# A change to a kernel

A Trainium2 kernel in raw Bass. Each change is traced through the code before it is run; then its result is given, and at the end why.

## The inputs

From the reference program:

~~~python
kernel_name = 'mk_seq_postln_d1_jaxref_r4_cb6094'
_drawn_inputs = setup_inputs
def setup_inputs(seed: int=0):
    np.random.seed(seed)
    _w = jnp.asarray
    def _L0_attn_setup():
        import jax, jax.numpy as jnp
        import numpy as np
        B, T, D = (4, 1024, 256)
        def _rmsnorm(y, w):
            return y * jax.lax.rsqrt(jnp.mean(y * y, axis=-1, keepdims=True) + 1e-06) * w
        key = jax.random.key(seed)
        ks = jax.random.split(key, 6)
        std = np.sqrt(2.0 / D).astype(np.float32)
        return {'x': jax.random.normal(ks[0], (B, T, D), dtype=jnp.float32), 'Wr': jax.random.normal(ks[1], (D, D), dtype=jnp.float32) * std, 'Wk': jax.random.normal(ks[2], (D, D), dtype=jnp.float32) * std, 'Wv': jax.random.normal(ks[3], (D, D), dtype=jnp.float32) * std, 'Wo': jax.random.normal(ks[4], (D, D), dtype=jnp.float32) * std, 'decay': jnp.ones((D,), dtype=jnp.float32) * 0.99, 'ln_w': jnp.ones((D,), dtype=jnp.float32)}
    _L0_attn_in = _L0_attn_setup()
    def _L0_ffn_setup():
        import jax, jax.numpy as jnp
        import numpy as np
        def _binarize(w):
            alpha = jax.lax.stop_gradient(jnp.mean(jnp.abs(w), axis=1, keepdims=True))
            bw = alpha * jnp.sign(w)
            return w + jax.lax.stop_gradient(bw - w)
        key = jax.random.key(seed)
        k1, k2, k3, k4, k5 = jax.random.split(key, 5)
        D, H = (256, 1024)
        x = jax.random.normal(k1, (64, 196, D), dtype=jnp.float32)
        w1 = jax.random.normal(k2, (H, D), dtype=jnp.float32) * 0.02
        b1 = jax.random.normal(k3, (H,), dtype=jnp.float32) * 0.02
        w2 = jax.random.normal(k4, (D, H), dtype=jnp.float32) * 0.02
        b2 = jax.random.normal(k5, (D,), dtype=jnp.float32) * 0.02
        return {'x': x, 'w1': w1, 'b1': b1, 'w2': w2, 'b2': b2}
    _L0_ffn_in = _L0_ffn_setup()
    _d = {'L0_attn_x': _L0_attn_in['x'], 'L0_attn_Wr': _L0_attn_in['Wr'], 'L0_attn_Wk': _L0_attn_in['Wk'], 'L0_attn_Wv': _L0_attn_in['Wv'], 'L0_attn_Wo': _L0_attn_in['Wo'], 'L0_attn_decay': _L0_attn_in['decay'], 'L0_attn_ln_w': _L0_attn_in['ln_w'], 'L0_ffn_w1': _L0_ffn_in['w1'], 'L0_ffn_b1': _L0_ffn_in['b1'], 'L0_ffn_w2': _L0_ffn_in['w2'], 'L0_ffn_b2': _L0_ffn_in['b2']}
    _x0 = _d['L0_attn_x']
    _d['L0_attn_x'] = jax.random.normal(jax.random.fold_in(jax.random.key(seed), 1), (8, 2048, 256), dtype=_x0.dtype)
    del _x0
    return _d
def setup_inputs(seed=0):
    import zlib
    import numpy as np
    out = dict(_drawn_inputs(seed))
    spreads = {'L0_attn_decay': (0.9900000095367432, 0.2), 'L0_attn_ln_w': (1.0, 0.2)}
    factors = {'L0_ffn_b1': 8.0, 'L0_ffn_b2': 2.923}
    for name, (base, spread) in spreads.items():
        noise = np.random.default_rng([zlib.crc32(name.encode()), seed]).standard_normal(out[name].shape)
        drawn = base * np.exp(spread * noise) if base else spread * noise
        out[name] = jnp.asarray(drawn.astype(out[name].dtype))
    for name, factor in factors.items():
        out[name] = (out[name] * factor).astype(out[name].dtype)
    return out
~~~

## The kernel

This version passes the check below. Parts that the changes do not touch are left out, as marked.

~~~python
import concourse.bass as bass
from concourse import mybir
from contextlib import ExitStack
P = 128
def postln_layer_kernel(nc, x, Wr, Wk, Wv, Wo, decay, ln_w, w1, b1, w2, b2, out):
    fp32, fp16, bf16 = mybir.dt.float32, mybir.dt.float16, mybir.dt.bfloat16
    ALU, ACT, AX = mybir.AluOpType, mybir.ActivationFunctionType, mybir.AxisListType
    B, T, D = x.shape
    H = w1.shape[0]
    CH = 512
    CPB = T // CH
    NCH = B * CPB
    TT = CH // P
    DC = D // P
    HC = H // P
# ... lines 16 to 22 left out
    CLIP_SCALE, LOG_CLIP = 1e-10, 23.025850929940457
    CLIP_DEC = 1e-7
    x_v = x.rearrange("b (c tt p) d -> (b c) p tt d", c=CPB, p=P)
    out_v = out.rearrange("b (c tt p) d -> (b c) p tt d", c=CPB, p=P)
    ctx = ExitStack()
    with ctx:
        def sb(name, shape, dt=fp32):
            return ctx.enter_context(nc.sbuf_tensor(name, shape, dt))
        def sem(name):
            return ctx.enter_context(nc.semaphore(name))
        ident = sb("ident", [P, P])
# ... lines 34 to 36 left out
        ones_16 = sb("ones_16", [P, P], bf16)
        proj_hi = sb("proj_hi", [P, 3, DC, D], fp16)
        proj_lo = sb("proj_lo", [P, 3, DC, D], fp16)
        wo_hi = sb("wo_hi", [P, DC, D], fp16)
        wo_lo = sb("wo_lo", [P, DC, D], fp16)
        wo_inv = sb("wo_inv", [P, 1])
# ... lines 43 to 49 stand in the diff
        fold = sb("fold", [P, TT, P // TT])
        quarter = sb("quarter", [P, TT, TT])
        y_part = sb("y_part", [P, TT, TT])
        ms_all = sb("ms_all", [P, TT, TT])
        x_sq = sb("x_sq", [P, TT, D], bf16)
        hid_scale = sb("hid_scale", [P, 1])
        decay_f = sb("decay_f", [P, DC, CH])
        clip_g = sb("clip_g", [P, DC, T])
        w_inv = sb("w_inv", [P, 3])
        proj_in = sb("proj_in", [P, 3, DC, D])
        wo_in = sb("wo_in", [P, DC, D])
        w1_in = sb("w1_in", [P, HC, D])
        w2_in = sb("w2_in", [P, DC, H])
# ... lines 63 to 70 stand in the diff
        lnw_scl = sb("lnw_scl", [P, DC])
        alpha1 = sb("alpha1", [P, HC])
        alpha2 = sb("alpha2", [P, DC])
        hid_bound = sb("hid_bound", [P, 2, HC])
        x_in = [sb(f"x_in{n}", [P, TT, D]) for n in range(CPB)]
        x_scl = sb("x_scl", [P, CPB, 5])
# ... lines 77 to 79 left out
        x_hi, x_lo = x_t[:, 0], x_t[:, 1]
        r_tanh = sb("r_tanh", [P, DC, CH])
        k_sb = sb("k_sb", [P, DC, CH])
        kvg = sb("kvg", [P, DC, CH])
        state = [sb(f"state{n}", [P, DC, CH]) for n in range(2)]
        y = sb("y", [P, DC, CH])
        y_hi = sb("y_hi", [P, DC, CH], fp16)
        y_lo = sb("y_lo", [P, DC, CH], fp16)
        bounds = sb("bounds", [P, DC + 1])
# ... lines 89 to 92 left out
        y_sq = sb("y_sq", [P, DC, CH])
        y_sqs = sb("y_sqs", [P, CH])
# ... lines 95 to 104 left out
        res = [sb(f"res{n}", [P, TT, D]) for n in range(CPB)]
        x1_st = sb("x1_st", [P, 2, TT, D], fp16)
        x1_t = sb("x1_t", [P, 2, TT, DC, P], fp16)
        x1_hi, x1_lo = x1_t[:, 0], x1_t[:, 1]
        hid = sb("hid", [P, HC, CH])
        hid_hi = sb("hid_hi", [P, HC, CH], fp16)
        hid_lo = sb("hid_lo", [P, HC, CH], fp16)
# ... lines 112 to 124 left out
        ps_o = ctx.enter_context(nc.psum_tensor("ps_o", [P, 2, CH], fp32))
        ps_f = ctx.enter_context(nc.psum_tensor("ps_f", [P, 2, CH], fp32))
        ps_r = ctx.enter_context(nc.psum_tensor("ps_r", [P, 3, CH], fp32))
        ps_s = ctx.enter_context(nc.psum_tensor("ps_s", [P, CH], fp32))
        f1_bank = [ps_f[:, 0, :], ps_f[:, 1, :], ps_r[:, 2, :]]
        NF = len(f1_bank)
        proj_bank = [ps_o[:, 0, :], ps_o[:, 1, :], ps_f[:, 0, :]]
# ... lines 132 to 148 stand in the diff
        s_sgn, s_sgn2, s_ready = sem("sgn_s"), sem("sgn2_s"), sem("weights_ready_s")
        s_w1T, s_w2T = sem("w1T_s"), sem("w2T_s")
        s_winv, s_wscl, s_proj_hi, s_alpha = sem("winv_s"), sem("wscl_s"), sem("proj_hi_s"), sem("alpha_s")
        s_clip, s_exp = sem("clip_s"), sem("exp_s")
        s_lnw, s_wo_hi = sem("lnw_s"), sem("wo_hi_s")
        s_passed = [sem("passed_pool_s"), sem("passed_dve_s")]
        s_x_in = [sem(f"x_in_s{n}") for n in range(CPB)]
        s_xscl, s_xun = sem("xscl_s"), sem("xun_s")
        s_xtmp = sem("xtmp_s")
        s_tx, s_xh, s_xl, s_xt = sem("tx_s"), sem("xh_s"), sem("xl_s"), sem("xt_s")
        s_proj, s_r, s_kg, s_kvg = sem("proj_s"), sem("r_s"), sem("kg_s"), sem("kvg_s")
        s_scan, s_y, s_ysq, s_ysqs = sem("scan_s"), sem("y_s"), sem("ysq_s"), sem("ysqs_s")
        s_yq, s_yq2, s_yscl, s_yinv2, s_yh, s_yl = (sem(n) for n in (
            "yq_s", "yq2_s", "yscl_s", "yinv2_s", "yh_s", "yl_s"))
        s_bounds, s_xbounds = sem("bounds_s"), sem("xbounds_s")
        s_sums, s_root = sem("sums_s"), sem("root_s")
        s_fold, s_ypart, s_msall = sem("fold_s"), sem("ypart_s"), sem("msall_s")
        s_o, s_ms, s_rms, s_u = sem("o_s"), sem("ms_s"), sem("rms_s"), sem("u_s")
        s_ust, s_umv, s_uve, s_urstd = sem("ust_s"), sem("umv_s"), sem("uve_s"), sem("urstd_s")
        s_x1, s_t1, s_x1h, s_x1l, s_x1t = sem("x1_s"), sem("t1_s"), sem("x1h_s"), sem("x1l_s"), sem("x1t_s")
        s_hh_odd = sem("hh_odd_s")
        s_issued = sem("issued_s")
        s_f1, s_gelu, s_hh, s_hl = sem("f1_s"), sem("gelu_s"), sem("hh_s"), sem("hl_s")
        s_f2, s_zmul, s_x1b, s_zadd = sem("f2_s"), sem("zmul_s"), sem("x1b_s"), sem("zadd_s")
        s_diag, s_arow = sem("diag_s"), sem("arow_s")
        s_hidden, s_hread, s_row = sem("hidden_s"), sem("hidden_read_s"), sem("alpha2_row_s")
        s_xsq, s_xroot = sem("xsq_s"), sem("xroot_s")
        s_zst, s_zmv, s_zve, s_zrstd, s_zout = sem("zst_s"), sem("zmv_s"), sem("zve_s"), sem("zrstd_s"), sem("zout_s")
        s_zlast = sem("zlast_s")
        s_uneg, s_ushift = sem("uneg_s"), sem("ushift_s")
        s_zneg, s_zshift = sem("zneg_s"), sem("zshift_s")
        s_stored = [sem(f"stored_s{n}") for n in range(CPB)]
        def stand_alone(eng):
            eng.sem_inc(s_passed[eng is nc.vector], 1)
        def steps_of(eng, prologue, step):
            prologue()
            with eng.Fori(0, B - 1) as b:
                for j in range(CPB):
                    step(b * CPB + j, b, j, NCH)
            for j in range(CPB):
                step((B - 1) * CPB + j, B - 1, j, CPB - j)
# ... lines 190 to 193 left out
        def tile_groups(left):
            n = HC // 2 if left > 2 else 1
            return [slice(h, h + n) for h in range(0, HC, n)]
        POOL_TILES = [[2, 3], [1, 3, 5, 6]]
        ACT_TILES = [[h for h in range(HC) if h not in tiles] for tiles in POOL_TILES]
        pairs = [slice(h, h + 2) for h in range(0, HC, 2)]
        block = ctx.enter_context(nc.Block())
        @block.sync
# ... lines 202 to 213 stand in the diff
            load(1, 0, 1)
            sp.dma_start(wo_in[:, :, :], Wo.rearrange("(c p) d -> p c d", p=P)).then_inc(s_wo_in, 16)
# ... lines 216 to 223 stand in the diff
            sp.wait_ge(s_sgn, 1)
            sp.dma_start(w1T[:, :, :, :].rearrange("p hc dc t -> p (hc dc) t"),
                         w1_sgn[:, :, :].rearrange("p hc d -> p (hc d)"), transpose=True).then_inc(s_w1T, 16)
            sp.wait_ge(s_sgn2, 1)
            sp.dma_start(w2T[:, :, :, :].rearrange("p dc hc t -> p (dc hc) t"),
                         w2_sgn[:, :, :].rearrange("p dc h -> p (dc h)"), transpose=True).then_inc(s_w2T, 16)
            def transpose(dst, src):
                return sp.dma_start(dst[:, :, :, :, :].rearrange("p s tt dc t -> p (s tt dc) t"),
                                    src[:, :, :, :].rearrange("p s tt d -> p (s tt d)"), transpose=True)
            def step(i, b, j, left):
                if left > 4:
                    sp.wait_ge(s_u, TT * i + TT)
                    load(i + 4, b + 1, j)
                if left > 2:
                    sp.wait_ge(s_x1l, i + 2)
                    sp.wait_ge(s_f1, HC * i + HC)
                    sp.sem_inc(s_issued, 1)
                    transpose(x1_t, x1_st).then_inc(s_x1t, 16)
                if left > 3:
                    sp.wait_ge(s_xl, i + 4)
                    sp.wait_ge(s_proj, 6 * i + 18)
                    sp.sem_inc(s_issued, 1)
                    transpose(x_t, x_st).then_inc(s_xt, 16)
                if left == 1:
                    for part in (slice(0, 2), slice(2, 3), slice(3, TT)):
                        if part.stop <= TT // 2:
                            sp.wait_ge(s_zout, TT * i + TT + part.stop)
                        else:
                            sp.wait_ge(s_zlast, part.stop - TT // 2)
                        sp.dma_start(out_v[i][:, part], res[j][:, part, :]).then_inc(s_stored[j], 16)
            steps_of(sp, lambda: None, step)
            for n in range(CPB):
                sp.wait_ge(s_stored[n], 16 + 16 * B + (32 if n == CPB - 1 else 0))
        @block.tensor
        def _(pe):
            def transposes(dst, src, c, tts=range(TT)):
                for tt in tts:
                    for dc in range(DC):
                        last = nc.tensor.transpose(banks(dst)[:, tt, dc * P:(dc + 1) * P],
                                                   src[:, tt, dc * P:(dc + 1) * P], ident[:, :])
                return last
            def TX(c, b, j, first=False, slot=0):
                if not first:
                    pe.wait_ge(s_kg, DC * c)
                    pe.wait_ge(s_kvg, DC * c)
                pe.wait_ge(s_x_in[j], 16 * b + 16)
                transposes(x_bank[slot][:, 0:DC, :], x_in[j], c).then_inc(s_tx, 1)
            def R(c, first, looped=True, ecs=range(DC), slot=0, ms=range(3)):
# ... lines 272 to 278 stand in the diff
                            pe.wait_ge(s_kg, DC * c + ec)
                        if m == 1 and (ec or slot):
                            pe.wait_ge(s_kvg, DC * c + ec)
                        if m == 2 and (ec or not first):
                            pe.wait_ge(s_r, DC * c + ec)
# ... lines 284 to 293 stand in the diff
                                n += 1
                        last.then_inc(s_proj, 1)
            def sum_rows(c):
                pe.wait_ge(s_ypart, c + 1)
                nc.tensor.matmul(ps_sums, fold[:, :, :].rearrange("p q t -> p (q t)"),
                                 y_part[:, :, :].rearrange("p tt q -> p (tt q)"), start=True,
                                 stop=True).then_inc(s_sums, 1)
            def O(c, k, last_chunk=False):
# ... lines 302 to 308 left out
                elif k == 1:
# ... lines 310 to 329 left out
            def T1(c, j, first):
                if not first:
                    pe.wait_ge(s_gelu, HC * c)
                for tt in range(TT):
                    pe.wait_ge(s_x1, TT * c + tt + 1)
                    last = transposes(ps_f[:, :, :], res[j], c, (tt,))
                last.then_inc(s_t1, 1)
            def F1(c, left, tiles=range(HC), moved=False, gates=2, sums_of=None):
                if moved:
                    pe.wait_ge(s_x1t, 16 * c + 16)
                pe.wait_ge(s_x1h, c + 1)
                pe.wait_ge(s_x1l, c + 1)
                for hc in tiles:
# ... lines 343 to 352 left out
                    for dc in range(DC):
                        for n, xx in enumerate((x1_hi, x1_lo)):
# ... lines 355 to 361 left out
            def idle_products(bank, n):
                for _ in range(n):
                    nc.tensor.transpose(bank[:, 0:P], ident[:, :], ident[:, :])
            def sum_xbound(c):
                pe.wait_ge(s_xsq, c + 1)
                nc.tensor.matmul(ps_bounds[:, DC:DC + 1], ones_16[:, :], bounds_16[:, DC:DC + 1], start=True,
                                 stop=True).then_inc(s_xbounds, 1)
            def sum_bounds(c, left):
                pe.wait_ge(s_ysq, 2 * c + 2)
                n = DC
                if left > 4:
                    pe.wait_ge(s_xsq, c + 3)
# ... lines 374 to 426 left out
            def proj_transposes(n):
                pe.wait_ge(s_proj_in[n], 16)
                for dc in range(DC):
                    for ec in range(DC):
                        last = nc.tensor.transpose(proj_bank[n][:, dc * D + ec * P:dc * D + (ec + 1) * P],
                                                   proj_in[:, n, ec, dc * P:(dc + 1) * P], ident[:, :])
                last.then_inc(s_setup_pe, 1)
            def wo_transposes():
                pe.wait_ge(s_wo_in, 16)
                for dc in range(DC):
                    for ec in range(DC):
                        last = nc.tensor.transpose(ps_f[:, 1, dc * D + ec * P:dc * D + (ec + 1) * P],
# ... lines 439 to 449 stand in the diff
                proj_transposes(1)
                pe.wait_ge(s_wscl, 1)
                sum_wmax(ps_wmax[:, 1:2], 1, 1, 2)
                proj_transposes(2)
                idle_products(ps_f[:, 1, :], TT)
                R(0, True, looped=False, ecs=(0,), ms=(0,))
                pe.wait_ge(s_wscl, 2)
                sum_wmax(ps_wmax[:, 2:3], 2, 1, 3)
                R(0, True, looped=False, ecs=(0,), ms=(1,))
                R(0, True, looped=False, ecs=(0,), ms=(2,))
# ... lines 460 to 464 left out
                R(0, True, looped=False, ecs=(1,))
                R(1, False, looped=False, ecs=(0,), slot=1)
                sum_bounds(0, NCH)
                pe.wait_ge(s_setup_v, 2)
                TX(2, 0, 2, True, slot=2)
                R(1, False, looped=False, ecs=(1,), slot=1)
                O(0, 0)
                R(2, False, looped=False, ecs=(0,), slot=2)
                idle_products(ps_f[:, 1, :], 6)
                R(2, False, looped=False, ecs=(1,), slot=2, ms=range(2))
                T1(0, 0, True)
                R(2, False, looped=False, ecs=(1,), slot=2, ms=(2,))
# ... lines 477 to 485 left out
                idle_products(ps_s, 8)
# ... lines 487 to 489 left out
            def step(i, b, j, left):
# ... lines 491 to 493 left out
                elif left > 1:
                    F2(i, left, [((0, 2), range(0, HC))] + odd[:1])
                    T1(i + 1, (j + 1) % CPB, False)
# ... lines 497 to 512 left out
                elif left > 1:
# ... lines 514 to 516 left out
        def _(act):
            def xh(c, j, slot=0):
                act.wait_ge(s_tx, c + 1)
                act.wait_ge(s_xscl, c + 1)
                nc.scalar.activation(flat(x_split[slot][0]), banks(x_bank[slot][:, 0:DC, :]), ACT.Copy,
                                     scale=x_scl[:, j, 0:1]).then_inc(s_xh, 1)
            def r_gates(c, j, ecs=range(DC)):
                act.wait_ge(s_xun, c + 1)
                for ec in ecs:
                    act.wait_ge(s_proj, 6 * c + 3 * ec + 3)
                    nc.scalar.activation(r_tanh[:, ec, :], ps_r[:, 2, :], ACT.Tanh,
                                         scale=x_scl[:, j, 4:5]).then_inc(s_r, 1)
            def ysq(c, ecs=range(DC), y=y):
                for ec in ecs:
                    act.wait_ge(s_y, 2 * c + ec + 1)
                    nc.scalar.activation(y_sq[:, ec, :], y[:, ec, :], ACT.Square,
                                         accum_out=bounds[:, ec:ec + 1]).then_inc(s_ysq, 1)
# ... lines 534 to 536 left out
            def xh_rows(c, j):
                act.wait_ge(s_xscl, c + 1)
                act.wait_ge(s_xt, 16 * c - 32)
                nc.scalar.activation(x_st[:, 0], x_in[j][:, :, :], ACT.Copy,
                                     scale=x_scl[:, j, 0:1]).then_inc(s_xh, 1)
            def x1h_rows(c, j):
                act.wait_ge(s_x1, TT * c + TT)
                act.wait_ge(s_x1t, 16 * c)
                nc.scalar.activation(x1_st[:, 0], res[j][:, :, :], ACT.Copy, scale=X1S).then_inc(s_x1h, 1)
            def x1h(c, nth):
                act.wait_ge(s_t1, nth)
                nc.scalar.activation(flat(x1_hi), banks(ps_f[:, :, :]), ACT.Copy, scale=X1S).then_inc(s_x1h, 1)
            def gelu(c, tiles=range(HC)):
                for hc in tiles:
                    act.wait_ge(s_f1, HC * c + hc + 1)
# ... lines 552 to 563 stand in the diff
            def norm1(c, b, j):
                act.wait_ge(s_ushift, c)
                act.wait_ge(s_stored[j], 16 * b + 16)
                for tt in range(TT):
                    nc.scalar.activation(res[j][:, tt, :], u[:, tt, :], ACT.Identity, bias=u_shift[:, tt:tt + 1],
                                         scale=u_rstd[:, tt:tt + 1]).then_inc(s_x1, 1)
            def store(c, j):
                act.wait_ge(s_zout, TT * c + 2 * TT)
                act.sem_inc(s_issued, 1)
                act.dma_start(out_v[c], res[j][:, :, :]).then_inc(s_stored[j], 16)
            def norm2(c, j, last=False):
                act.wait_ge(s_zshift, c + 1)
                for tt in range(TT // 2 if last else TT):
                    nc.scalar.activation(res[j][:, tt, :], res[j][:, tt, :], ACT.Identity,
                                         bias=z_shift[:, tt:tt + 1], scale=z_rstd[:, tt:tt + 1]).then_inc(s_zout, 1)
            def hh(c, part):
# ... lines 580 to 603 stand in the diff
            def wo_split_hi():
                act.wait_ge(s_setup_pe, 4)
                act.wait_ge(s_lnw, 1)
                for dc in range(DC):
                    nc.scalar.activation(wo_hi[:, dc, :], ps_f[:, 1, dc * D:(dc + 1) * D], ACT.Copy,
                                         scale=lnw_scl[:, dc:dc + 1]).then_inc(s_wo_hi, 1)
# ... lines 610 to 612 left out
            def alphas1():
                act.wait_ge(s_w1_in, 16)
                for hc in range(HC):
                    nc.scalar.activation(w1_in[:, hc, :], w1_in[:, hc, :], ACT.Abs,
                                         accum_out=alpha1[:, hc:hc + 1]).then_inc(s_alpha, 1)
            def alphas2():
                act.wait_ge(s_w2_in, 16)
                for dc in range(DC):
                    nc.scalar.activation(w2_in[:, dc, :], w2_in[:, dc, :], ACT.Abs,
                                         accum_out=alpha2[:, dc:dc + 1]).then_inc(s_alpha, 1)
            def take_alpha2_row():
                act.wait_ge(s_arow, 1)
# ... lines 625 to 633 stand in the diff
                xsq(1, 0, 1)
                r_gates(0, 0, (0,))
                clip_table(2)
                xh(1, 1, slot=1)
                signs(w1_in, w1_sgn, s_w1_in, s_sgn)
                xsq(2, 0, 2)
# ... lines 640 to 646 left out
                clip_table(3)
# ... lines 648 to 652 left out
                xsq(3, 0, 3, looped=True)
# ... lines 654 to 675 left out
            def second_part(i, b, j, left):
                hh(i, tile_groups(left)[1])
                r_gates(i + 2, (j + 2) % CPB, (0,))
                norm1(i + 1, b + (j + 1) // CPB, (j + 1) % CPB)
                x1h_rows(i + 1, (j + 1) % CPB)
                r_gates(i + 2, (j + 2) % CPB, (1,))
                if left > 3:
                    xh_rows(i + 3, (j + 3) % CPB)
            def step(i, b, j, left):
                if left > 2:
                    ysq(i + 2, (0,))
                    if left > 4:
                        xsq(i + 4, b + 1, j, looped=True)
                    ysq(i + 2, (1,))
                if left > 3:
# ... lines 691 to 695 left out
                    second_part(i + 1, b + (j + 1) // CPB, (j + 1) % CPB, left - 1)
                    norm2(i, j)
                elif left > 1:
# ... lines 699 to 702 left out
                    for part in tile_groups(left - 1):
                        if part.start > 3 or left == 2:
                            gelu(i + 1, range(part.start, part.stop))
                        if part.start in ACT_TILES[left == 2]:
                            hh(i + 1, part)
                if left == 3:
                    norm1(i + 2, b + (j + 2) // CPB, (j + 2) % CPB)
# ... lines 710 to 716 left out
        def _(dve):
            def xl(c, j, slot=0):
                dve.wait_ge(s_xh, c + 1)
                nc.vector.scalar_tensor_tensor(out=flat(x_split[slot][1]), in0=banks(x_bank[slot][:, 0:DC, :]),
                                               scalar=x_scl[:, j, 0:1], in1=flat(x_split[slot][0]), op0=ALU.mult,
                                               op1=ALU.subtract).then_inc(s_xl, 1)
# ... lines 723 to 735 left out
            def kvs(c, j, ec, between=None):
                dve.wait_ge(s_xun, c + 1)
                dve.wait_ge(s_proj, 6 * c + 3 * ec + 1)
                nc.vector.scalar_tensor_tensor(out=k_sb[:, ec, :], in0=ps_r[:, 0, :], scalar=x_scl[:, j, 2:3],
                                               in1=clip_g[:, ec, j * CH:(j + 1) * CH], op0=ALU.mult,
# ... lines 741 to 743 left out
                dve.wait_ge(s_proj, 6 * c + 3 * ec + 2)
                dve.wait_ge(s_kg, DC * c + ec + 1)
                nc.vector.scalar_tensor_tensor(out=kvg[:, ec, :], in0=ps_r[:, 1, :], scalar=x_scl[:, j, 3:4],
                                               in1=k_sb[:, ec, :], op0=ALU.mult,
                                               op1=ALU.mult).then_inc(s_kvg, 1)
            def scans(c, j, ec, y=y):
                dve.wait_ge(s_kvg, DC * c + ec + 1)
                dve.wait_ge(s_r, DC * c + ec + 1)
                first = state[(j + 1) % 2][:, ec, CH - 1:CH] if j % CPB else 0.0
                nc.vector.tensor_tensor_scan(state[j % 2][:, ec, :], decay_f[:, ec, :], kvg[:, ec, :], first,
                                             ALU.mult, ALU.add).then_inc(s_scan, 1)
                dve.wait_ge(s_scan, 2 * c + ec + 1)
                nc.vector.scalar_tensor_tensor(out=y[:, ec, :], in0=r_tanh[:, ec, :], scalar=1.0,
                                               in1=state[j % 2][:, ec, :], op0=ALU.add,
# ... lines 758 to 775 left out
            def residual1(c, j, src=o_tok, first=False):
                dve.wait_ge(s_rms, c + 1)
                if not first:
                    dve.wait_ge(s_x1, TT * c)
                for tt in range(TT):
                    if tt % 2 == 0:
                        dve.wait_ge(s_o, 2 * c + tt // 2 + 1)
                    nc.vector.scalar_tensor_tensor(out=u[:, tt, :], in0=src[:, tt, :], scalar=rms[:, tt:tt + 1],
                                                   in1=x_in[j][:, tt, :], op0=ALU.mult,
# ... lines 785 to 793 left out
            def norm1(c, b, j):
                dve.wait_ge(s_urstd, c + 1)
                dve.wait_ge(s_stored[j], 16 * b + 16)
# ... lines 797 to 799 left out
            def xl_rows(c, j):
                dve.wait_ge(s_xh, c + 1)
                nc.vector.scalar_tensor_tensor(out=x_st[:, 1], in0=x_in[j][:, :, :], scalar=x_scl[:, j, 0:1],
                                               in1=x_st[:, 0], op0=ALU.mult, op1=ALU.subtract).then_inc(s_xl, 1)
# ... lines 804 to 807 left out
            def x1l(c):
                dve.wait_ge(s_x1h, c + 1)
                nc.vector.scalar_tensor_tensor(out=flat(x1_lo), in0=banks(ps_f[:, :, :]), scalar=X1S,
                                               in1=flat(x1_hi), op0=ALU.mult,
                                               op1=ALU.subtract).then_inc(s_x1l, 1)
            def hl(c, part, tail=None, first=False):
                if first:
                    dve.wait_ge(s_hh, part.stop)
                elif tail is None:
                    dve.wait_ge(s_hh, HC * c + (HC // 2 if part.stop <= HC // 2 else HC))
                elif part.start in POOL_TILES[tail]:
                    dve.wait_ge(s_hh_odd,  len(POOL_TILES[0]) * tail + POOL_TILES[tail].index(part.start) + 1)
                else:
                    dve.wait_ge(s_hh, HC * (NCH - 2) + len(ACT_TILES[0]) * tail +
                                ACT_TILES[tail].index(part.start) + 1)
                nc.vector.scalar_tensor_tensor(out=hid_lo[:, part, :], in0=hid[:, part, :], scalar=hid_scale[:, :],
                                               in1=hid_hi[:, part, :], op0=ALU.mult,
                                               op1=ALU.subtract).then_inc(s_hl, part.stop - part.start)
# ... lines 826 to 830 left out
            def zadd(c, j):
                dve.wait_ge(s_zmul, 2 * c + 2)
                dve.wait_ge(s_x1b, 16 * c + 16)
                nc.vector.tensor_tensor(res[j][:, :, :], z_t[:, :, :], res[j][:, :, :], ALU.add).then_inc(s_zadd, 1)
            def z_last(c, j):
                dve.wait_ge(s_x1b, 16 * c + 16)
                dve.wait_ge(s_zneg, c)
                for tts in ((0, 1), (2,), (3,)):
# ... lines 839 to 842 left out
                    for tt in tts:
                        dve.wait_ge(s_zmul, 2 * c + tt + 1)
                        nc.vector.tensor_tensor(res[j][:, tt, :], z_t[:, tt, :], res[j][:, tt, :],
                                                ALU.add).then_inc(s_zadd, 1)
                    for tt in tts:
                        dve.wait_ge(s_zadd, c + tt + 2)
# ... lines 849 to 859 left out
            def zstats(c, j, apart=False):
                dve.wait_ge(s_zadd, c + 2)
# ... lines 862 to 869 left out
            chain = sem("dve_setup_chain")
# ... lines 871 to 875 left out
            def proj_maximum(n):
                dve.wait_ge(s_proj_in[n], 16)
                nc.vector.tensor_reduce(w_max[:, n:n + 1], proj_in[:, n], AX.XY, ALU.max,
                                        apply_absolute_value=True).then_inc(s_wmax, 1)
# ... lines 880 to 883 left out
            def proj_split_lo(n):
                dve.wait_ge(s_proj_hi, n + 1)
                nc.vector.scalar_tensor_tensor(out=proj_lo[:, n].rearrange("p c e -> p (c e)"), in0=proj_bank[n],
                                               scalar=w_scl[:, n:n + 1],
                                               in1=proj_hi[:, n].rearrange("p c e -> p (c e)"), op0=ALU.mult,
                                               op1=ALU.subtract).then_inc(s_setup_ev, 1)
            dve.wait_ge(s_ident, 1)
            nc.vector.tensor_reduce(quarters[:, :], ident[:, :].rearrange("p (q t) -> p q t", q=TT), AX.X,
                                    ALU.add).then_inc(s_fold, 1)
            dve.wait_ge(s_fold, 1)
            nc.vector.tensor_scalar(quarter[:, :, :], quarters[:, :].rearrange("p (o q) -> p o q", o=1).to_broadcast(
# ... lines 895 to 924 stand in the diff
                                        apply_absolute_value=True).then_inc(s_wmax, 1)
            def wo_scale():
                dve.wait_ge(s_wsum, 4)
                link(nc.vector.tensor_scalar_max(w_max[:, 3:5], ps_womax, TINY_ROOT))
                link(nc.vector.tensor_scalar(w_max[:, 3:4], w_max[:, 3:4], w_max[:, 4:5], 1.0 / TOP, ALU.mult,
# ... lines 930 to 932 left out
                nc.vector.tensor_scalar(lnw_scl[:, :], lnw_c[:, :], w_scl[:, 3:4], None, ALU.mult).then_inc(s_lnw, 1)
            def wo_split_lo():
                dve.wait_ge(s_wo_hi, DC)
                for dc in range(DC):
                    last = nc.vector.scalar_tensor_tensor(out=wo_lo[:, dc, :], in0=ps_f[:, 1, dc * D:(dc + 1) * D],
                                                          scalar=lnw_scl[:, dc:dc + 1], in1=wo_hi[:, dc, :],
                                                          op0=ALU.mult, op1=ALU.subtract)
# ... lines 940 to 946 stand in the diff
                nc.vector.tensor_reduce(w_max[:, 5:6], hid_bound[:, 1, :], AX.X, ALU.max).then_inc(s_wmax, 1)
                nc.vector.tensor_scalar_mul(f1_scale[:, :], alpha1[:, :], 1.0 / (D * X1S)).then_inc(s_ready, 1)
            def hidden_scale():
                dve.wait_ge(s_wsum, 5)
                nc.vector.tensor_scalar_max(w_max[:, 5:6], ps_wmax[:, 5:6], TINY).then_inc(s_hread, 1)
# ... lines 952 to 957 left out
            def prologue():
# ... lines 959 to 961 left out
                wo_maxima()
                scans(0, 0, 0)
                xl(1, 1, slot=1)
                kvs(0, 0, 1)
                wo_scale()
# ... lines 967 to 972 stand in the diff
                block_sums(0)
                yl(0)
                xl(2, 2, slot=2)
                mean_sq(0)
                kvs(1, 1, 1)
                residual1(0, 0, first=True)
# ... lines 979 to 991 left out
                hl(0, pairs[0], first=True)
# ... lines 993 to 996 left out
                hl(0, pairs[1], first=True)
                hl(0, pairs[2], first=True)
                x1l_rows(1, 1)
                hl(0, pairs[3], first=True)
                scans(2, 2, 1)
                dve.wait_ge(s_row, TT // 2)
            def first_part(i, b, j, left):
                parts = tile_groups(left)
                if left == 2:
                    for part in parts[:2]:
                        hl(i, part, 0)
                residual1(i + 1, (j + 1) % CPB, o_tok if left > 2 else o_last)
                if left > 2:
                    ustats(i + 1)
                    kvs(i + 2, (j + 2) % CPB, 0, between=lambda: hl(i, pairs[0]))
                    for part in pairs[1:]:
                        hl(i, part)
                    x1l_rows(i + 1, (j + 1) % CPB)
                    scans(i + 2, (j + 2) % CPB, 0)
                    kvs(i + 2, (j + 2) % CPB, 1)
                    scans(i + 2, (j + 2) % CPB, 1)
                else:
                    ustats(i + 1)
                    for part in parts[2:]:
                        hl(i, part, 0)
                    zstats(i - 1, (j - 1) % CPB)
                    x1l(i + 1)
            def step(i, b, j, left):
                if left > 3:
                    xl_rows(i + 3, (j + 3) % CPB)
# ... lines 1027 to 1041 left out
                elif left == 1:
                    z_last(i, j)
                    norm2_last_half(i, j)
                if left > 2:
                    first_part(i + 1, b + (j + 1) // CPB, (j + 1) % CPB, left - 1)
                if left == 2:
                    for part in tile_groups(left - 1):
                        hl(i + 1, part, 1)
            steps_of(dve, prologue, step)
        @block.gpsimd
        def _(pool):
# ... lines 1053 to 1061 left out
            def x1b(c, j):
                pool.wait_ge(s_x1l, c + 1)
                pool.wait_ge(s_zadd, c + 1)
                pool.sem_inc(s_issued, 1)
# ... lines 1066 to 1076 left out
            def diagonal():
                pool.wait_ge(s_hidden, 1)
                for dc in range(DC):
                    last = nc.gpsimd.tensor_scalar(diag[:, dc, :], ident[:, :], alpha2[:, dc:dc + 1], 1.0, ALU.mult,
# ... lines 1081 to 1100 left out
            def hh_odd(c, part):
                pool.wait_ge(s_gelu, HC * c + part.stop)
                nc.gpsimd.tensor_scalar(hid_hi[:, part, :], hid[:, part, :], hid_scale[:, :], 1.0, ALU.mult,
                                        ALU.mult).then_inc(s_hh_odd, 1)
            def root_z(c):
                pool.wait_ge(s_zmv, TT * c + TT)
                pool.wait_ge(s_zout, TT * c + TT)
# ... lines 1108 to 1115 left out
            def root_z_half(c, half):
                cols = slice(2 * half, 2 * half + 2)
                pool.wait_ge(s_zmv, TT * c + 2 * half + 2)
                pool.wait_ge(s_zout, TT * c + TT)
# ... lines 1120 to 1131 left out
            nc.gpsimd.memset(ident[:, :], 0.0).then_inc(s_zeroed, 1)
# ... lines 1133 to 1140 left out
            nc.gpsimd.affine_select(out=ident[:, :], in_=ident[:, :], compare_op=ALU.not_equal, fill=1.0, base=0,
                                    pattern=[[-1, P]], channel_multiplier=1).then_inc(s_ident, 1)
            nc.gpsimd.memset(log_clip[:, :], LOG_CLIP)
            nc.gpsimd.iota(steps[:, :], [[1, T]], base=0, channel_multiplier=0,
                           allow_small_or_imprecise_dtypes=True).then_inc(s_const, 1)
            pool.wait_ge(s_const, 1)
            pool.wait_ge(s_fold, 2)
# ... lines 1148 to 1154 stand in the diff
            unscales(0, 0)
            def prologue():
                scales(1, 1)
                unscales(1, 1)
                ysqs(0)
                y_scale(0)
# ... lines 1161 to 1172 left out
                pool.wait_ge(s_b2_in, 16)
                x1b(0, 0)
                root_u(1, True)
            def step(i, b, j, left):
                if left == 2:
                    x1b(i + 1, (j + 1) % CPB)
# ... lines 1179 to 1184 left out
                if left in (2, 3):
                    for h in POOL_TILES[left == 2]:
                        hh_odd(i + 1, slice(h, h + 1))
# ... lines 1188 to 1190 left out
                if left == 3:
                    root_u(i + 2, True)
                    x1b(i + 1, (j + 1) % CPB)
# ... lines 1194 to 1198 left out
                if left > 3:
                    root_u(i + 2, True)
                    x1b(i + 1, (j + 1) % CPB)
# ... lines 1202 to 1223 left out
~~~

## The check

Each version is built for the chip and then run in the instruction-level simulator with its race detector on. The run must end, and the outputs must be finite and agree with the reference within bounds. A version can fail by a data race, a semaphore race, a deadlock, NaN or inf, wrong values, a read of memory that it has not written, or a refusal by the build. The simulator fills memory that was never written with NaN and refuses most reads of bytes that still belong to an earlier tile.

## Change 1, to the kernel above

~~~diff
--- before.py
+++ after.py
@@ -43,7 +43,6 @@
         w1T = sb("w1T", [P, HC, DC, P], fp16)
         w2T = sb("w2T", [P, DC, HC, P], fp16)
         f1_scale = sb("f1_scale", [P, HC])
-        b1c = sb("b1c", [P, HC])
         b2_row = sb("b2_row", [P, TT, D])
         alpha2_row = sb("alpha2_row", [P, TT // 2, D])
         diag = sb("diag", [P, DC, P])
@@ -63,8 +62,11 @@
         w1_sgn = sb("w1_sgn", [P, HC, D], fp16)
         w2_sgn = sb("w2_sgn", [P, DC, H], fp16)
         steps = sb("steps", [P, T])
-        lnw_c = sb("lnw_c", [P, DC])
-        dec_c = sb("dec_c", [P, 3, DC])
+        rows = sb("rows", [2 * DC + HC, P])
+        rows_c = sb("rows_c", [P, 2 * DC + HC])
+        lnw_c = rows_c[:, DC:2 * DC]
+        b1c = rows_c[:, 2 * DC:2 * DC + HC]
+        dec_c = sb("dec_c", [P, 2, DC])
         log_clip = sb("log_clip", [P, 1])
         w_max = sb("w_max", [P, 6])
         w_scl = sb("w_scl", [P, 6])
@@ -132,17 +134,18 @@
         o_tok = ps_o[:, :, :].rearrange("p a (b d) -> p (a b) d", d=D)
         z_bank = [t[:, n, 0:D] for t in (ps_o, ps_r) for n in range(2)]
         o_last = ps_r[:, 0:2, :].rearrange("p a (b d) -> p (a b) d", d=D)
-        x_bank, x_split = [ps_r, ps_o, ps_f], [(x_hi, x_lo), (x1_hi, x1_lo), (x_hi, x_lo)]
+        x_bank, x_split = [ps_r[:, 1:3, :], ps_o, ps_f], [(x_hi, x_lo), (x1_hi, x1_lo), (x_hi, x_lo)]
         ps_sums = ps_s[:, 0:TT * TT]
         ps_bounds = ps_s[:, TT * TT:TT * TT + DC + 1]
         bounds_16 = bounds[:, :].bitcast(bf16)[:, 1::2]
         ps_wmax = ps_s[:, TT * TT + DC + 1:TT * TT + DC + 7]
+        ps_rows = ps_s[:, P // 2:P // 2 + 2 * DC + HC]
         ps_womax = ps_f[:, 0, 0:2]
         ps_arow = ps_s[:, CH - D:CH]
         w_max_16 = w_max[:, :].bitcast(bf16)[:, 1::2]
         s_proj_in = [sem(f"proj_in_s{n}") for n in range(3)]
         s_wo_in, s_w1_in, s_w2_in = (sem(n) for n in ("wo_in_s", "w1_in_s", "w2_in_s"))
-        s_decay_in, s_lnw_in, s_b1_in, s_b2_in = (sem(n) for n in ("decay_in_s", "lnw_in_s", "b1_in_s", "b2_in_s"))
+        s_rows_in, s_rows_t, s_rows, s_b2_in = (sem(n) for n in ("rows_in_s", "rows_t_s", "rows_s", "b2_in_s"))
         s_zeroed, s_ident, s_const = sem("zeroed_s"), sem("ident_s"), sem("const_s")
         s_wmax, s_wsum = sem("wmax_s"), sem("wsum_s")
         s_setup_pe, s_setup_ev, s_setup_v, s_setup_a = (sem(n) for n in ("setup_pe", "setup_ev", "setup_v", "setup_a"))
@@ -202,12 +205,6 @@
         def _(sp):
             def load(c, b, j):
                 sp.dma_start(x_in[j][:, :, :], x_v[c]).then_inc(s_x_in[j], 16)
-            for n in range(CPB):
-                sp.sem_inc(s_stored[n], 16)
-            sp.sem_inc(s_zout, TT)
-            sp.sem_inc(s_xt, 16)
-            sp.sem_inc(s_x1t, 16)
-            sp.sem_inc(s_zadd, 1)
             load(0, 0, 0)
             for n, w in enumerate((Wk, Wv, Wr)):
                 sp.dma_start(proj_in[:, n], w.rearrange("(c p) d -> p c d", p=P)).then_inc(s_proj_in[n], 16)
@@ -216,8 +213,12 @@
             sp.dma_start(w1_in[:, :, :], w1.rearrange("(c p) d -> p c d", p=P)).then_inc(s_w1_in, 16)
             sp.dma_start(w2_in[:, :, :], w2.rearrange("(c p) h -> p c h", p=P)).then_inc(s_w2_in, 16)
             load(2, 0, 2)
-            sp.dma_start(b1c[:, :], b1.rearrange("(c p) -> p c", p=P),
-                         allow_slow_non_contiguous=True).then_inc(s_b1_in, 16)
+            for n in range(CPB):
+                sp.sem_inc(s_stored[n], 16)
+            sp.sem_inc(s_zout, TT)
+            sp.sem_inc(s_xt, 16)
+            sp.sem_inc(s_x1t, 16)
+            sp.sem_inc(s_zadd, 1)
             sp.dma_start(b2_row[:, :, :], b2.rearrange("(o n d) -> o n d", o=1, n=1).to_broadcast(
                 [P, TT, D])).then_inc(s_b2_in, 16)
             load(3, 0, 3)
@@ -272,7 +273,8 @@
                 if looped:
                     pe.wait_ge(s_xt, 16 * c - 16)
                 pe.wait_ge(s_xh, c + 1)
-                pe.wait_ge(s_xl, c + 1)
+                if not first:
+                    pe.wait_ge(s_xl, c + 1)
                 for ec in ecs:
                     for m in ms:
                         if m == 0 and (ec or slot):
@@ -284,10 +286,16 @@
                         if m == 2 and not ec and looped:
                             pe.wait_ge(s_gelu, HC * c - 2 * HC + 6)
                         if first and not ec:
-                            pe.wait_ge(s_setup_ev, m + 1)
+                            pe.wait_ge(s_proj_hi, m + 1)
+                            if m:
+                                pe.wait_ge(s_xl, c + 1)
                         n = 0
                         for w, xx in ((proj_hi, x_split[slot][0]), (proj_hi, x_split[slot][1]),
                                       (proj_lo, x_split[slot][0])):
+                            if first and not ec and not m and n == DC:
+                                pe.wait_ge(s_xl, c + 1)
+                            if first and not ec and n == 2 * DC:
+                                pe.wait_ge(s_setup_ev, m + 1)
                             for dc in range(DC):
                                 last = nc.tensor.matmul(ps_r[:, m, :], w[:, m, dc, ec * P:(ec + 1) * P],
                                                         xx[:, :, dc, :], start=(n == 0), stop=(n == 3 * DC - 1))
@@ -439,11 +447,14 @@
                                                    wo_in[:, ec, dc * P:(dc + 1) * P], ident[:, :])
                 last.then_inc(s_setup_pe, 1)
             def prologue():
+                n = 2 * DC + HC
                 pe.wait_ge(s_ident, 1)
+                pe.wait_ge(s_rows_in, 48)
+                nc.tensor.transpose(ps_rows, rows[:, :], ident[0:n, 0:n]).then_inc(s_rows_t, 1)
                 pe.wait_ge(s_x_in[0], 16)
-                transposes(x_bank[0][:, 0:DC, :], x_in[0], 0, (0, 1))
+                transposes(x_bank[0][:, 0:DC, :], x_in[0], 0, (0, 1, 2))
                 sum_xbound(0)
-                transposes(x_bank[0][:, 0:DC, :], x_in[0], 0, (2, 3)).then_inc(s_tx, 1)
+                transposes(x_bank[0][:, 0:DC, :], x_in[0], 0, (3,)).then_inc(s_tx, 1)
                 proj_transposes(0)
                 pe.wait_ge(s_xtmp, 1)
                 sum_wmax(ps_wmax[:, 0:1], 0, 1, 1)
@@ -552,12 +563,12 @@
                     nc.scalar.activation(hid[:, hc, :], f1_bank[hc % NF], ACT.Gelu,
                                          bias=b1c[:, hc:hc + 1],
                                          scale=f1_scale[:, hc:hc + 1]).then_inc(s_gelu, 1)
-            def xsq(c, b, j, first=False, looped=False):
+            def xsq(c, b, j, looped=False):
                 act.wait_ge(s_x_in[j], 16 * b + 16)
                 if looped:
                     act.wait_ge(s_xbounds, 2)
                     act.wait_ge(s_bounds, c - 2)
-                elif not first:
+                else:
                     act.wait_ge(s_xbounds, c)
                 nc.scalar.activation(x_sq[:, :, :], x_in[j][:, :, :], ACT.Square,
                                      accum_out=bounds[:, DC:DC + 1]).then_inc(s_xsq, 1)
@@ -580,24 +591,22 @@
                 act.wait_ge(s_gelu, HC * c + part.stop)
                 nc.scalar.activation(hid_hi[:, part, :], hid[:, part, :], ACT.Copy,
                                      scale=hid_scale[:, :]).then_inc(s_hh, part.stop - part.start)
-            act.dma_start(dec_c[:, 0, :], decay.rearrange("(c p) -> p c", p=P),
-                          allow_slow_non_contiguous=True).then_inc(s_decay_in, 16)
-            act.dma_start(lnw_c[:, :], ln_w.rearrange("(c p) -> p c", p=P),
-                          allow_slow_non_contiguous=True).then_inc(s_lnw_in, 16)
-            act.wait_ge(s_decay_in, 16)
-            nc.scalar.activation(dec_c[:, 1, :], dec_c[:, 0, :], ACT.Sigmoid).then_inc(s_setup_a, 1)
+            for row, w in ((0, decay), (DC, ln_w), (2 * DC, b1)):
+                n = HC if row == 2 * DC else DC
+                act.dma_start(rows[row:row + n, :], w.rearrange("(c p) -> c p", p=P)).then_inc(s_rows_in, 16)
+            act.wait_ge(s_rows_t, 1)
+            nc.scalar.activation(dec_c[:, 0, :], ps_rows[:, 0:DC], ACT.Sigmoid).then_inc(s_setup_a, 1)
             act.wait_ge(s_setup_v, 1)
-            nc.scalar.activation(dec_c[:, 2, :], dec_c[:, 1, :], ACT.Ln).then_inc(s_setup_a, 1)
+            nc.scalar.activation(dec_c[:, 1, :], dec_c[:, 0, :], ACT.Ln).then_inc(s_setup_a, 1)
             act.wait_ge(s_const, 1)
             nc.scalar.activation(warm[:, :], ones_col[:, :], ACT.Exp)
-            xsq(0, 0, 0, first=True)
             def proj_split_hi(n):
                 act.wait_ge(s_setup_pe, n + 1)
                 act.wait_ge(s_wscl, n + 1)
                 nc.scalar.activation(proj_hi[:, n].rearrange("p c e -> p (c e)"), proj_bank[n], ACT.Copy,
                                      scale=w_scl[:, n:n + 1]).then_inc(s_proj_hi, 1)
             def clip_table(n):
-                act.wait_ge(s_clip, DC)
+                act.wait_ge(s_clip, DC * n + DC)
                 for dc in range(DC):
                     part = clip_g[:, dc, n * CH:(n + 1) * CH]
                     nc.scalar.activation(part, part, ACT.Exp, bias=log_clip[:, :]).then_inc(s_exp, 1)
@@ -625,9 +634,9 @@
                 for n in range(TT // 2):
                     nc.scalar.activation(alpha2_row[:, n, :], ps_arow, ACT.Copy).then_inc(s_row, 1)
             def prologue():
-                clip_table(0)
                 xh(0, 0)
                 proj_split_hi(0)
+                clip_table(0)
                 proj_split_hi(1)
                 clip_table(1)
                 proj_split_hi(2)
@@ -895,30 +904,40 @@
                 [P, TT, TT]), 1.0 / D, None, ALU.mult)
             nc.vector.tensor_reduce(fold[:, 0, :], ident[:, :].rearrange("p (q t) -> p t q", q=TT), AX.X,
                                     ALU.add).then_inc(s_fold, 1)
-            dve.wait_ge(s_decay_in, 16)
+            def clip_logs(n):
+                dve.wait_ge(s_const, 1)
+                dve.wait_ge(s_setup_a, 2)
+                part = slice(n * CH, (n + 1) * CH)
+                for dc in range(DC):
+                    nc.vector.tensor_scalar(clip_g[:, dc, part], steps[:, part], dec_c[:, 1, dc:dc + 1], -LOG_CLIP,
+                                            ALU.mult, ALU.min).then_inc(s_clip, 1)
+            dve.wait_ge(s_rows_t, 1)
+            nc.vector.tensor_copy(rows_c[:, :], ps_rows).then_inc(s_rows, 1)
             dve.wait_ge(s_setup_a, 1)
-            nc.vector.tensor_scalar_max(dec_c[:, 1, :], dec_c[:, 1, :], CLIP_DEC).then_inc(s_setup_v, 1)
-            dve.wait_ge(s_const, 1)
-            dve.wait_ge(s_setup_a, 2)
-            for dc in range(DC):
-                nc.vector.tensor_scalar(clip_g[:, dc, :], steps[:, :], dec_c[:, 2, dc:dc + 1], -LOG_CLIP, ALU.mult,
-                                        ALU.min).then_inc(s_clip, 1)
+            nc.vector.tensor_scalar_max(dec_c[:, 0, :], dec_c[:, 0, :], CLIP_DEC).then_inc(s_setup_v, 1)
+            dve.wait_ge(s_x_in[0], 16)
+            nc.vector.scalar_tensor_tensor(out=x_sq[:, :, :], in0=x_in[0][:, :, :], scalar=1.0, in1=x_in[0][:, :, :],
+                                           op0=ALU.mult, op1=ALU.mult,
+                                           accum_out=bounds[:, DC:DC + 1]).then_inc(s_xsq, 1)
+            proj_maximum(0)
             take_xbound(0, 0)
-            proj_maximum(0)
+            clip_logs(0)
             proj_scale(0)
             proj_maximum(1)
             xl(0, 0)
             proj_scale(1)
             proj_split_lo(0)
             proj_maximum(2)
+            clip_logs(1)
             proj_split_lo(1)
             proj_scale(2)
             dve.wait_ge(s_wscl, 3)
             nc.vector.tensor_scalar_mul(w_inv[:, 2:3], w_inv[:, 2:3], 0.5).then_inc(s_winv, 1)
+            clip_logs(2)
             proj_split_lo(2)
             def wo_maxima():
                 dve.wait_ge(s_wo_in, 16)
-                dve.wait_ge(s_lnw_in, 16)
+                dve.wait_ge(s_rows, 1)
                 nc.vector.tensor_reduce(w_max[:, 3:4], wo_in[:, :, :], AX.XY, ALU.max,
                                         apply_absolute_value=True).then_inc(s_wmax, 1)
                 nc.vector.tensor_reduce(w_max[:, 4:5], lnw_c[:, :], AX.X, ALU.max,
@@ -940,7 +959,7 @@
                 last.then_inc(s_setup_v, 1)
             def hidden_bound():
                 dve.wait_ge(s_alpha, HC)
-                dve.wait_ge(s_b1_in, 16)
+                dve.wait_ge(s_rows, 1)
                 link(nc.vector.scalar_tensor_tensor(out=hid_bound[:, 0, :], in0=b1c[:, :], scalar=-1.0,
                                                     in1=b1c[:, :], op0=ALU.mult, op1=ALU.max))
                 link(nc.vector.tensor_tensor(hid_bound[:, 1, :], hid_bound[:, 0, :], alpha1[:, :], ALU.add))
@@ -967,6 +986,7 @@
                 scans(0, 0, 1)
                 wo_split_lo()
                 take_bounds(0, 2)
+                clip_logs(3)
                 dve.wait_ge(s_exp, 2 * DC)
                 kvs(1, 1, 0)
                 scans(1, 1, 0, y_second)
@@ -1148,7 +1168,7 @@
             nc.gpsimd.tensor_copy(fold[:, 1:TT, :], fold[:, 0:1, :].to_broadcast([P, TT - 1, P // TT]))
             pool.wait_ge(s_setup_v, 1)
             for dc in range(DC):
-                nc.gpsimd.tensor_scalar(decay_f[:, dc, :], steps[:, 0:CH], 0.0, dec_c[:, 1, dc:dc + 1],
+                nc.gpsimd.tensor_scalar(decay_f[:, dc, :], steps[:, 0:CH], 0.0, dec_c[:, 0, dc:dc + 1],
                                         ALU.mult, ALU.add)
             scales(0, 0)
             pool.wait_ge(s_winv, 1)
~~~

### Trace

1. Hunks in order.
- `b1c` buffer removed. New `rows` [12,128] and `rows_c` [128,12]; `lnw_c`=cols 2:4, `b1c`=cols 4:12; `dec_c` shrinks to [P,2,DC]. (DC=2, HC=8, TT=4, CPB=4.)
- `x_bank[0]` becomes `ps_r[:, 1:3, :]`.
- `ps_rows` = `ps_s[:, 64:76]`, same bank as `ps_bounds` (16:19) and `ps_wmax` (19:25).
- Semaphores `s_rows_in`, `s_rows_t`, `s_rows` replace the decay, lnw and b1 ones.
- SP: priming `sem_inc`s move after `load(2,0,2)`; b1 DMA removed.
- PE `R`: for `first`, the `s_xl` and `s_setup_ev` waits move inside; `s_proj_hi` wait added.
- PE prologue: transpose of `rows`; x transposes split 3+1.
- ACT `xsq` loses `first`.
- ACT: three row DMAs on `s_rows_in`; Sigmoid reads `ps_rows[:, 0:DC]`; first `xsq` removed.
- `clip_table` waits `s_clip >= 2n+2`; `clip_table(0)` moves later.
- DVE: `clip_logs(n)`, copy `ps_rows` to `rows_c`, x² with accumulator, reordering.
- `wo_maxima`, `hidden_bound` wait `s_rows`; `clip_logs(3)` added.
- Pool reads `dec_c[:, 0]`.

2. Row loads. The DMAs write rows 0:2, 2:4, 4:12, disjoint and covering all 12. Each adds 16. The only waiter is `pe.wait_ge(s_rows_in, 48)`, the full total, so no partial count can meet it. A DMA destination starting at partition 2 or 4 is a dim-0 slice with contiguous 512-byte rows.

3. The transpose. Input [12,128] fp32 from partition 0, identity `ident[0:12,0:12]`, output [128,12] fp32 inside one bank. `ident` is covered by `pe.wait_ge(s_ident, 1)`. Column c holds row c: decay 0:2, ln_w 2:4, b1 4:12, matching the views, and element (p,c) equals `w[c*128+p]` as before.

4. Readers of `ps_rows`. Are the two readers ordered?
- ACT: `act.wait_ge(s_rows_t, 1)` then Sigmoid reading `ps_rows[:, 0:DC]`, incrementing `s_setup_a`.
- DVE: `dve.wait_ge(s_rows_t, 1)` then `tensor_copy(rows_c, ps_rows)`, incrementing `s_rows`.
- DVE waits `s_setup_a >= 1` only after the copy. ACT has no wait on `s_rows` before the Sigmoid.
Both are released by the same increment and read bank `ps_s`, columns 64:66 in common, on all 128 partitions. The Trainium skill, PSUM — Partial Sum Buffer, states that any two engines on one bank and quadrant at once collide, a ScalarE read with a VectorE read included, and that colliding readers mostly get wrong data. No printed line orders them: an unordered bank conflict.

5. Next PE write to that bank. `sum_xbound(0)` writes `ps_bounds[:, 2:3]` after `pe.wait_ge(s_xsq, 1)`. `s_xsq` is now incremented by the DVE x² instruction. That instruction follows the copy on DVE and follows `dve.wait_ge(s_setup_a, 1)`, so the Sigmoid is complete. The PE does not wait on the copy's own `s_rows`; the copy sits two instructions earlier in the DVE FIFO, with `tensor_scalar_max` between. The matmul's `start=True` clears written-bits, not data. This pair rests on DVE order.

6. `dec_c` chain. Sigmoid writes `dec_c[:,0]` (`s_setup_a`=1); DVE max waits 1, increments `s_setup_v`=1; Ln waits `s_setup_v >= 1`, writes `dec_c[:,1]` (`s_setup_a`=2). `clip_logs` waits `s_setup_a >= 2`. Pool waits `s_setup_v >= 1` and reads `dec_c[:,0]`, the clipped sigmoid, alongside Ln's read. Every read has its writer behind a wait.

7. Clip counts. `clip_logs(n)` adds 2 each, in order 0,1,2,3, giving 2,4,6,8; `clip_table(n)` waits 2,4,6,8. Can a cycle form?
- `clip_table(0)` follows `proj_split_hi(0)`, needing `s_wscl >= 1` from `proj_scale(0)`; `clip_logs(0)` precedes it on DVE.
- `clip_table(1)` needs `clip_logs(1)`, after `proj_split_lo(0)` (needs `s_proj_hi >= 1`, earlier on ACT) and `proj_maximum(2)`.
- `clip_table(2)` follows `r_gates(0,0,(0,))`; `clip_logs(2)` precedes `proj_split_lo(2)`, and needs only `s_wscl >= 3`.
- `clip_logs(3)` follows `take_bounds(0, 2)`; ACT's `clip_table(3)` follows `xsq(2,0,2)` and lines 640 to 646. Whether `take_bounds` needs ACT work placed after `clip_table(3)` is in lines left out.
No cycle appears in the printed lines.

8. `s_wmax` and `s_wsum`. `proj_maximum(0)` now precedes `take_xbound(0,0)`; it needs only the Wk load. PE's `sum_wmax(...,0,1,1)` still follows `pe.wait_ge(s_xtmp, 1)`. The bodies of `take_xbound` and `sum_wmax` are left out.

9. `R` for chunk 0, ec=0. x transposes sit in `ps_r` banks 1 and 2, read by `xh` (ACT) then `xl` (DVE, after `s_xh`).
- m=0 writes bank 0, which `xl` no longer reads. n=0,1 use `proj_hi`, `x_hi`: `s_proj_hi >= 1`, `s_xh >= 1`. At n=2, `s_xl >= 1` before `x_lo`. At n=4, `s_setup_ev >= 1` before `proj_lo`.
- m=1 writes bank 1, m=2 bank 2: `if m: pe.wait_ge(s_xl, c + 1)` precedes both.
- ec=1 with `first`: no `s_xl` wait, but PE already passed it.
- `s_setup_ev >= m+1` matches `proj_split_lo(m)`.
The relocation of `x_bank[0]` is what permits the later wait; this hunk holds. `TX` with slot 0 waits `s_kg` and `s_kvg`, while bank 2 is read by `r_gates`; any such call is in lines left out, and the loop uses DMA transposes.

10. DVE x². It writes `x_sq` (bf16) and `bounds[:, 2:3]` after `s_x_in[0] >= 16`. Both inputs start at partition 0. The next writer, ACT `xsq(1,0,1)`, waits `s_xbounds >= 1`, from the matmul that waited `s_xsq >= 1`. `s_xsq` counts: DVE 1, then ACT 2, 3, ordered through that chain.

11. Moved priming increments. They run on SP before `load(3,0,3)` and before the transposes that add to `s_xt`, `s_x1t`. SP has no wait before them, so no deadlock. The first real increments of `s_zout`, `s_zadd`, `s_stored` come from work far downstream; they are ordered behind the priming only if that work depends on later SP DMAs, which the `w1T` transpose (issued after, needed by F1) provides. `norm1(0)` waits `s_stored[0] >= 16`, met only by the priming.

12. `rows_c` readers. `wo_maxima` and `hidden_bound` wait `s_rows >= 1`; `wo_scale` follows on DVE. ACT `gelu` reads `b1c` and `f1_scale`; the latter is written at the end of `hidden_bound`, after the `s_rows` wait, so whatever guards `f1_scale` also covers `b1c`.

13. Weighing. Counts, values and first writes close. The open item is step 4: the ACT Sigmoid and the DVE copy read bank `ps_s` on one shared release with nothing between them, on every schedule, and at the very start of the run. It is a read-against-read conflict, so the doubt is whether the detector counts it, but the hardware rule names it a collision. The forecast is a data race on that PSUM bank.

Verdict before the run: it fails with a data race (chance of passing: 30 in 100).

### Result

The version failed with a data race.

~~~text
PsumBankConflict: PSUM bank conflict (core 0): Activation READ(ps_s) and the earlier DVE READ(ps_s) both use PSUM bank 7, partitions 0-31, and nothing orders them: the earlier instruction is DVE instruction #4 and engine Activation is only synchronized with DVE instructions through #0.
Prior Instruction I-2947 : DVE TensorCopy wait:S[rows_t_s]>=1 out=[dt.float32@rows_c_set:[[12, 128], [1, 12]]] in=[dt.float32@ps_s_set+64:[[512, 128], [1, 12]]]  update:S[rows_s]++1
Current Instruction I-2227 : ACT Activation wait:S[rows_t_s]>=1 out=[dt.float32@dec_c_set:[[4, 128], [1, 2]]] in=[dt.float32@ps_s_set+64:[[512, 128], [1, 2]], 0, 1, 0] func=ActivationFunctionType.Sigmoid  update:S[setup_a]++1
~~~

## Trying a fix

Step 4 found this fault: the message's Activation is the Sigmoid and its DVE instruction #4 is `nc.vector.tensor_copy(rows_c[:, :], ps_rows)`. Both wait only for `s_rows_t` at 1 and read `ps_s`, bank 7. Waiting for the copy's own `s_rows` orders the Sigmoid after it.

~~~diff
--- before.py
+++ after.py
@@ -595,5 +595,5 @@
                 n = HC if row == 2 * DC else DC
                 act.dma_start(rows[row:row + n, :], w.rearrange("(c p) -> c p", p=P)).then_inc(s_rows_in, 16)
-            act.wait_ge(s_rows_t, 1)
+            act.wait_ge(s_rows, 1)
             nc.scalar.activation(dec_c[:, 0, :], ps_rows[:, 0:DC], ACT.Sigmoid).then_inc(s_setup_a, 1)
             act.wait_ge(s_setup_v, 1)
~~~

The copy needs only `s_rows_t`, so the new wait closes no cycle. The Sigmoid then finishes before `s_setup_a` lets the DVE reach the instruction behind `s_xsq`, so both reads are ordered before `sum_xbound(0)` writes the bank. `s_rows` is incremented once, so its count is exact. The left-out setup helpers and the moved clip work could still hold a second fault, but the printed chains close, so a pass is expected. Chance of passing: 85 in 100.

The patched version passed the check.

The run confirms that the Sigmoid behind `s_rows` is ordered after the copy and that no deadlock follows; the patched version was not run on a chip. The patch cures the fault and keeps the change. It gives up only the overlap of the two reads. Moving `dve.wait_ge(s_setup_a, 1)` above the copy would order the reads the other way round.

## Why change 1 failed

The deciding rule is in the Trainium skill, PSUM — Partial Sum Buffer: two engines may not use one bank and quadrant at once, reads against reads included. By that page such an overlap on trn2 raises `PSUM_COLLISION`; this kernel was not run on a chip. Before the change no such pair existed, because the Sigmoid read `dec_c[:, 0, :]` in SBUF.

The trace in hindsight. The forecast was right, and step 4 decided it. Step 7 says too much in that `clip_logs(2)` needs only `s_wscl >= 3`: `proj_split_lo(1)`, which waits `s_proj_hi >= 2`, also precedes it on DVE, and still no cycle follows in the printed lines. Step 11 says too much in its "only if": `x1b(0, 0)` waits for `s_zadd` at 1, which only the priming can meet, and `zadd(0, 0)` waits for `s_x1b`, so the first real increment of `s_zadd` is ordered behind its priming without any later SP DMA. The result settles the doubt of step 13: the detector counts a read against a read. The pair of step 5, the copy against the `sum_xbound` matmul, is ordered before the patch too, through `s_xsq`, whose increment sits on a later DVE compute instruction than the copy; in the patched version `s_rows` also puts the copy's completion ahead of `s_setup_a` and so of `s_xsq`. Steps 7, 8, 9 and 12 rested partly on left-out lines (`take_bounds`, `take_xbound`, `sum_wmax`, calls of `TX`, the guard of `f1_scale`), and step 11 on an assumed dependence; the patched version keeps that code and clears it in the simulator only.

To carry over. When a change gives a PSUM result readers on two engines, check that a semaphore orders the readers against each other. A shared wait on the producer releases both together, and reads of one bank and quadrant by two engines collide when they overlap in time.
